# Conditioned gated feed-forward with ternary octonion-structured weights and residual add

A Trainium2 kernel in raw Bass, and a series of changes to it. Each change is traced through the code, then its result is given.

The kernel takes tiles of 256 token rows and works through twelve chunks per tile, four for each of three windows of hidden rows; the middle window (`MID`) uses half of the rows and handles 32 further ones in two extra `rest` passes. PE forms shared and own products of ternary weights with fp16 high and low operands in PSUM, and DVE adds the shared part (`p_sb`), multiplies gate by up half and makes the low parts. ACT applies Silu, copies up halves and splits the hidden values into `h_op` and `h_f`, Pool and DVE form the pair sums for z, and the down products are added to the residual. Each engine runs its own queue, and explicit semaphores with counts per chunk (`g_ready`, `u_ready`, `silu_ready`, `h_ready`, `h_hi_ready`, `h_copied`) order much of the reuse of banks and buffers.

## The inputs

The reference program's inputs, by name, type and shape:

~~~text
x: float32 [32, 64, 1024]
itok_B_0_15: int32 [32]
L0_cond_weights: float32 [16, 64, 64]
L0_ffn_w_gate: float32 [8, 341, 128]
L0_ffn_w_up: float32 [8, 341, 128]
L0_ffn_w_down: float32 [8, 128, 341]
~~~

## The kernel

This version passes the check below. Parts that the changes do not touch are left out, as marked.

~~~python
import itertools
from contextlib import ExitStack
import concourse.bass as bass
from concourse import mybir
ALU = mybir.AluOpType
ACT = mybir.ActivationFunctionType
F32 = mybir.dt.float32
F16 = mybir.dt.float16
BF16 = mybir.dt.bfloat16
I32 = mybir.dt.int32
AX = mybir.AxisListType
P = 128
TOK = 256
SUB = TOK // P
TRIPLES = [(1, 2, 3), (1, 4, 5), (1, 7, 6), (2, 4, 6), (2, 5, 7), (3, 4, 7), (3, 6, 5)]
GAM = (1, -1, 1, 1)
TAU = (-1, 1, -1, -1)
G2 = (-1, 1)
T2 = (-1, 1)
def octonion_signs():
    s = {(0, 0): 1}
    for i in range(1, 8):
        s[0, i] = 1
        s[i, 0] = 1
        s[i, i] = -1
    for a, b, c in TRIPLES:
        for x, y in ((a, b), (b, c), (c, a)):
            s[x, y] = 1
            s[y, x] = -1
    return [[s[i ^ k, i] for i in range(8)] for k in range(8)]
RHO = (1, 1, 1, 1, 1, 1, 1, -1)
KAPPA = (1, 1, 1, -1, 1, 1, 1, 1)
F_SIGN = {(0, 0): (1, 1, -1, 1), (0, 1): (1, -1, -1, -1), (1, 0): (-1, 1, 1, -1), (1, 1): (1, 1, -1, -1)}
def parity(n):
    return -1 if bin(n).count("1") % 2 else 1
def weight(*terms):
    return tuple(sorted(terms))
def plan():
    e = octonion_signs()
    part, q, pr, r = {}, {}, {}, {}
    for K in range(4):
        for p in range(4):
            a, b, c, d = e[K][p], e[K][p + 4], e[K + 4][p], e[K + 4][p + 4]
            A = K ^ p
            B = A + 4
# ... lines 46 to 53 left out
    for a in range(2):
        for b in range(2):
            X, Y = part[2 * a, 2 * b], part[2 * a, 2 * b + 1]
            Z, W = part[2 * a + 1, 2 * b], part[2 * a + 1, 2 * b + 1]
# ... lines 58 to 61 left out
            else:
                q[a, b] = weight((Y[0], T2[b] * Y[1]))
                pr[2 * a, b] = (weight(X, (Y[0], -T2[b] * Y[1])), 2 * b)
                pr[2 * a + 1, b] = (weight(W, (Y[0], -G2[a] * Y[1])), 2 * b + 1)
    for K in range(4):
        for h in range(2):
            total = {}
            def add(w, f, i):
                for j, s in w:
                    total[j, i] = total.get((j, i), 0) + s * f
            def add_s(w, f, p):
                add(w, f, p)
                add(w, f * TAU[p], p + 4)
            f = GAM[K] if h else 1
            g = G2[K // 2] if K % 2 else 1
            for b in range(2):
                add_s(q[K // 2, b], f * g, 2 * b)
# ... lines 79 to 97 left out
                        corr[h, v, p] = (K, weight((j + 4 * (h ^ v), 8 * e[K + 4 * h][p + 4 * v])))
            assert sorted(corr[h, v, p][0] for p in range(4)) == [0, 1, 2, 3]
    return corr
def build(nc, x, cond, cond_w, w_gate, w_up, w_down, out, count):
    NB, C, D = x.shape
    NQ = w_gate.shape[1]
    NT = NB * C // TOK
    BPT = TOK // C
    assert D == 8 * P and 2 * C == P and w_gate.shape == w_up.shape == w_down.shape == (P, NQ, 8, P)
    CHUNKS = [(K, w) for w in range(NQ) for K in range(4)]
    NC = len(CHUNKS)
    NU = NC // 2
    MID, HALF, REST = 1, P // 2, P // 4
    assert NQ == 3 and count // (8 * P) - 2 * P <= HALF + REST
    ROWS = [P, HALF + REST, P]
    NR = 2 * NQ
    NOP = 14
    TOP_Y = float(2 ** 14)
    TOP_H = float(2 ** 14)
    SQRT_SHIFT = float(2 ** 64)
    Y_AFTER = {0: 0, 1: 1, 2: 2, 3: 3}
    NORM_AFTER = 5
    SCALES_AFTER = 8
    Y_AT_FIRST = {(1, 1): 0, (2, 1): 1, (3, 0): 2, (3, 1): 3}
    NORM_AT_FIRST = (4, 1)
    TERN_AFTER = {1: (1, 1), 3: (0, 2), 5: (1, 2)}
    TABLE_AFTER = {0: (0, 1), 2: (1, 1), 4: (0, 2), 6: (1, 2)}
    DOWN_AFTER = {0: 0, 6: 1, 7: 2}
    SCALES_AFTER_FIRST = 4
    Z_LO_AFTER = {7: 0, 8: 1, 10: 2, 11: 3}
    Z_LO_AFTER_FIRST = {8: 0, 9: 1, 10: 2, 11: 3}
    CORR_AFTER = (8, 9, 10, 11)
    MIX_AT = [(c, half) for c in range(6, 12) for half in range(2)]
    Y_PIECES = [slice(0, 4), slice(4, 8), slice(8, 14)]
    NY = len(Y_PIECES)
    wq, wpr, wr = plan()
    corr = down_plan()
    def both(j, a, b):
        return weight((j, a), (j + 4, b))
# ... lines 137 to 142 left out
    NSLOT = len(slots)
    e_sign = octonion_signs()
    KINDS = [[(1, 1), (1, -1), (-1, 1)], [(1, 1), (-1, -1), (-1, 1)]]
    def direct_place(K, i):
        j = K ^ i
        return KINDS[j // 4].index((e_sign[K][i], e_sign[K + 4][i])), j
    NBUILD = 8
    xr = x.rearrange("b c t -> (b c) t")
    outr = out.rearrange("b c t -> (b c) t")
    with ExitStack() as ctx:
        def sb(name, shape, dt):
            return ctx.enter_context(nc.sbuf_tensor(name, shape, dt))
        def sem(name):
            return ctx.enter_context(nc.semaphore(name))
        table = [sb("gate_table", [P, NSLOT, NQ - 1, P], F16), sb("up_table", [P, NSLOT, NQ - 1, P], F16)]
        mid_table = sb("mid_table", [P, NSLOT, 2, HALF], F16)
        direct = sb("direct", [P, 3, 8, 2, 2, REST], F16)
        down_u = sb("down_u", [P, NQ, 2, 4, 2, P], F16)
# ... lines 161 to 163 left out
        y_sq = sb("y_sq", [P, 8, TOK], BF16)
        h_op = sb("h_op", [P, NC, 2, 2, TOK], F16)
        z_op = sb("z_op", [P, NR, 2, 4, TOK], F16)
        h_f = sb("h_f", [P, NC, 2, TOK], F32)
        h_pairs = sb("h_pairs", [P, 2, 2, TOK], F32)
        z_f = sb("z_f", [P, 4, TOK], F32)
# ... lines 170 to 183 left out
        ps = ctx.enter_context(nc.psum_tensor("ps", [P, 8, 512], F32))
# ... lines 185 to 187 left out
        def of_window(ap, n):
            return ap[:, n * raw_n:(n + 1) * raw_n].rearrange("p (j o) -> p j o", j=8)
# ... lines 190 to 196 left out
        def col(n, w=1):
            return small[:, n:n + w]
# ... lines 199 to 204 left out
        def of_tile(T, n):
            return col(24 + 16 * (T % 2) + n)
        def y_norm2(T):
            return of_tile(T, 0)
        def y_pow(T):
            return of_tile(T, 1)
        def y_down(T):
            return of_tile(T, 2)
        def y_up(T):
            return of_tile(T, 3)
        def h_bound(T):
            return of_tile(T, 4)
        def h_pow(T):
            return of_tile(T, 5)
        def h_up(T):
            return of_tile(T, 6)
        def gate_scale(T):
            return of_tile(T, 7)
        def up_scale(T):
            return of_tile(T, 8)
        def down_scale(T):
            return of_tile(T, 9)
        Q_BANK, Y_BANK = 6, 7
        def bank_r(s, m):
            return ps[:, 3 * s + m, :].rearrange("p (h t) -> p h t", h=2)
        def bank_pr(s):
            return ps[:, 3 * s + 2, :].rearrange("p (m t) -> p m t", m=2)
        bank_q = ps[:, Q_BANK, :].rearrange("p (m t) -> p m t", m=2)
        def bank_mid(K):
            return ps[:, (0, 3, 1, 4)[K], :].rearrange("p (h t) -> p h t", h=2)
        def bank_mid_pr(K):
            return ps[:, 3 * (K % 2) + 2, :].rearrange("p (i t) -> p i t", i=2)[:, K // 2]
        def mid_u(i):
            return ud_sb[:].rearrange("p s r h o -> p (s r h o)").rearrange("p (i a t) -> p i a t", i=2, a=2)[0:HALF, i % 2]
        def bank_rest(i):
            return ps[:, 3 * i, :].rearrange("p (k t) -> p k t", k=2)
        def bank_y(T, r):
            n = [Y_BANK, 0, 1, 2][r] if T == 0 else Y_BANK
            return ps[:, n, :].rearrange("p (i t) -> p i t", i=2)
        bank_norm = ps[:, Y_BANK, 0:TOK]
        def totals(m):
            return ps[:, Y_BANK, TOK:TOK + 1] if m == 2 else ps[:, 3 + m, 0:NQ]
        bank_mix = ps[:, Y_BANK, :].rearrange("p (r o) -> p r o", r=4)
        def down_banks(s):
            return {"c0": ps[:, 3 * s, :].rearrange("p (k o) -> p k o", k=4),
                    "c1": ps[:, 3 * s + 1, :].rearrange("p (k o) -> p k o", k=4),
                    "u0": ps[:, 3 * s + 2, :].rearrange("p (r h o) -> p r h o", r=2, h=2),
                    "u1": ps[:, Q_BANK + s, :].rearrange("p (r h o) -> p r h o", r=2, h=2)}
        gate_loaded = [sem(f"gate_loaded_{w}") for w in range(NQ)]
# ... lines 254 to 317 left out
        NS = 10
        z_dve = h_f[:, NC - 4:NC, 1, :]
        def z_of(k):
            return z_dve if k == NR - 1 else z_f[0:ROWS[k // 2]]
# ... lines 322 to 345 left out
        MIXES = [(w, h, v) for w in range(NQ) for h, v in F_SIGN]
# ... lines 347 to 359 left out
        def back(eng, T, s):
            n = SUB * T + s
            eng.wait_ge(c_added, n + 1)
            eng.wait_ge(wd_ready, n + 1)
            back_to_outputs(eng, s, 0).then_inc(w_added, 1)
            eng.wait_ge(w_added, n + 1)
            back_to_outputs(eng, s, 1).then_inc(o_ready, 1)
        def load_one_cond(eng, T, b):
            h = b % 2
            which = eng.value_load(idx_sb[0:1, T * BPT + b:T * BPT + b + 1], min_val=0, max_val=cond_w.shape[0] - 1)
            eng.dma_start(cond_bd[C * h:C * h + C, b // 2, C * h:C * h + C],
                          cond_w[bass.ds(which, 1), :, :].rearrange("a c d -> (a c) d")).then_inc(cond_loaded, 16)
# ... lines 372 to 374 left out
            def load_x(T):
                if T > 0:
                    sp.wait_ge(y_done, 4 * T)
                sp.dma_start(x_in[:], xr[T * TOK:(T + 1) * TOK, :].rearrange("(s p) t -> p s t", p=P)
                             ).then_inc(x_loaded, 16)
            def load_cond(T):
                for b in range(BPT):
                    load_one_cond(sp, T, b)
            def rows(T, s):
                return slice(T * TOK + s * P, T * TOK + (s + 1) * P)
            def load_residual(T, s):
                if T > 0:
                    sp.wait_ge(out_stored[s], 16 * T)
                sp.dma_start(o_sb[:, s, :], xr[rows(T, s), :]).then_inc(residual_loaded[s], 16)
            def store(T, s):
                sp.wait_ge(o_ready, SUB * T + s + 1)
                sp.dma_start(outr[rows(T, s), :], o_sb[:, s, :]).then_inc(out_stored[s], 16)
# ... lines 392 to 422 left out
        def _(pool):
# ... lines 424 to 429 left out
            for dst, value in ((ident, 1.0), (minus_ident, -1.0)):
                pool.affine_select(out=dst[:], in_=dst[:], compare_op=ALU.not_equal, fill=value, base=0,
                                   pattern=[[-1, P]], channel_multiplier=1).then_inc(ident_set, 1)
            def signed_add(dst, a, b, sign):
                return pool.tensor_tensor(dst, a, b, ALU.add if sign > 0 else ALU.subtract)
            def sum_y(T):
# ... lines 436 to 446 left out
            def round_of_z(T, k):
                n = (NR - 1) * T + k
                pool.wait_ge(h_copied, NC * T + 4 * (k // 2) + 4)
                if k // 2 == MID:
                    pool.wait_ge(rest_copied, 2 * T + 2)
                if n > 0:
                    pool.wait_ge(z_ready, n)
                pair_up(signed_add, k, h_pairs).then_inc(pairs_ready, 1)
                pool.wait_ge(pairs_ready, n + 1)
                if k > 0:
# ... lines 457 to 460 left out
                signed_add(z[:, 0:2], pairs[:, 0], pairs[:, 1], 1)
                signed_add(z[:, 2:4], pairs[:, 0], pairs[:, 1], -1).then_inc(z_ready, 1)
            pool.wait_ge(slots_built[0], NBUILD)
            sum_y(0)
# ... lines 465 to 483 left out
        def _(act):
            def copy_y(T, r):
                act.wait_ge(y_done, 4 * T + r + 1)
                if T > 0:
                    act.wait_ge(y_ready, NY * T)
                act.activation(y_f[:, 2 * r:2 * r + 2, :], bank_y(T, r), ACT.Copy).then_inc(y_copied, 1)
                if T > 0:
                    act.wait_ge(norm_done, T)
                act.activation(y_sq[:, 2 * r:2 * r + 2, :], bank_y(T, r), ACT.Square).then_inc(y_squared, 1)
            def y_hi(T):
                act.wait_ge(scales_set, NS * T + 5)
                if T > 0:
                    act.wait_ge(pr_done, NC * T)
                    act.wait_ge(up_done, NC * T)
                for i, ops in enumerate(Y_PIECES):
                    if i == NY - 1:
                        act.wait_ge(y_summed, 5 * T + 5)
                    act.activation(y_op[:, ops, 0, :], y_f[:, ops], ACT.Copy, scale=y_up(T)
                                   ).then_inc(y_hi_ready, 1)
            def split_h(T, c):
                n, s = NC * T + c, c % 2
                act.wait_ge(h_ready, n + 1)
                if T > 0 and c == 0:
                    act.wait_ge(down_u_done, SUB * T)
                if T == 0 and c % 4 == 0:
                    act.wait_ge(tern_ready[0], c // 4 + 1)
                    act.wait_ge(tern_ready[1], c // 4 + 1)
                mid = CHUNKS[c][1] == MID
                rows = slice(0, HALF) if mid else slice(0, P)
                bank = (bank_mid(CHUNKS[c][0]) if mid else bank_r(s, 0))[rows]
                act.activation(h_op[rows, c, :, 0, :], bank, ACT.Copy).then_inc(h_hi_ready, 1)
                if T > 0 and c % 4 == 0:
                    act.wait_ge(pairs_ready, (NR - 1) * (T - 1) + min(2 * (c // 4) + 2, NR - 1))
                    if c == NC - 4:
                        act.wait_ge(z_lo_ready, NR * T)
                act.activation(h_f[rows, c], bank, ACT.Copy).then_inc(h_copied, 1)
            def rest_silu(T, i):
                n = 2 * T + i
                act.wait_ge(rest_done, n + 1)
                act.wait_ge(h_ready, NC * T + 4 * MID + 3 + i)
                act.activation(mid_u(i), bank_rest(i)[HALF:P], ACT.Copy)
                gate = bank_rest(i)[0:HALF]
                act.activation(gate, gate, ACT.Silu, scale=gate_scale(T)[0:HALF]).then_inc(rest_silu_ready, 1)
            def split_rest(T, i):
                act.wait_ge(rest_h_ready, 2 * T + i + 1)
                slots_of_i = slice(4 * MID + 2 * i, 4 * MID + 2 * i + 2)
                for h in range(2):
                    last = act.activation(h_op[HALF:HALF + REST, slots_of_i, h, 0, :],
                                          bank_rest(i)[REST * h:REST * h + REST], ACT.Copy)
                last.then_inc(rest_hi_ready, 1)
                for h in range(2):
                    last = act.activation(h_f[HALF:HALF + REST, slots_of_i, h, :],
                                          bank_rest(i)[REST * h:REST * h + REST], ACT.Copy)
                last.then_inc(rest_copied, 1)
            def z_hi(T, k):
                if k == NR - 1:
                    act.wait_ge(z_ready_dve, T + 1)
                else:
                    act.wait_ge(z_ready, (NR - 1) * T + k + 1)
                if T == 0 and k % 2 == 0:
                    for m in range(2):
                        act.wait_ge(slots_built[m], NBUILD * min(NQ, k + 2))
                    if k > 0:
                        act.wait_ge(tern_ready[2], NQ)
                act.activation(z_op[0:ROWS[k // 2], k, 0], z_of(k), ACT.Copy).then_inc(z_hi_ready, 1)
            def first_tile_at(c, half):
                if (c, half) in MIX_AT:
                    mix_out(MIX_AT.index((c, half)))
                if (c, half) in Y_AT_FIRST:
                    copy_y(1, Y_AT_FIRST[c, half])
            def chunk(T, c):
                n, u, s = NC * T + c, NU * T + c // 2, c % 2
                K, w = CHUNKS[c]
                if s == 0:
                    act.wait_ge(q_done, u + 1)
                    if n > 0:
                        act.wait_ge(p_ready, n)
                    if w == MID:
                        act.activation(q_sb[:, K // 2], bank_q[:, K // 2], ACT.Copy).then_inc(q_copied, 1)
                    else:
                        act.activation(q_sb[:], bank_q, ACT.Copy).then_inc(q_copied, 1)
                if c == 4 * (MID + 1):
                    split_rest(T, 1)
                elif c > 0 and (w != MID or K == 0):
                    split_h(T, c - 1)
                if T == 0:
                    first_tile_at(c, 0)
                act.wait_ge(g_ready, n + 1)
                if w == MID:
                    if T > 0 and K == 0:
                        act.wait_ge(wd_ready, SUB * T)
                    act.wait_ge(h_ready, n - 1)
                    act.activation(mid_u(K), bank_mid(K)[HALF:P], ACT.Copy).then_inc(u_ready, 1)
                    gate = bank_mid(K)[0:HALF]
                    act.activation(gate, gate, ACT.Silu, scale=gate_scale(T)[0:HALF]).then_inc(silu_ready, 1)
                    if K > 0:
                        split_h(T, c - 1)
                else:
                    act.activation(bank_r(s, 0), bank_r(s, 0), ACT.Silu, scale=gate_scale(T)).then_inc(silu_ready, 1)
                if T == 0:
                    first_tile_at(c, 1)
            def copy_down(T, s):
                n = SUB * T + s
                act.wait_ge(down_u_done, n + 1)
                act.wait_ge(scales_set, NS * (T + 1))
                if T > 0:
                    act.wait_ge(wd_ready, n - 1)
                act.activation(ud_sb[:, s], down_banks(s)["u1"], ACT.Copy, scale=down_scale(T)).then_inc(ud_ready, 1)
            def mix_out(i):
                w, h, v = MIXES[i]
                act.wait_ge(down_mixed, i + 1)
                act.activation(down_u[:, w, v, :, h, :], bank_mix, ACT.Copy).then_inc(down_u_ready, 1)
            def sum_abs(n, src, size, dst):
                if n > 0:
                    act.wait_ge(abs_summed, n)
                act.activation(junk[:, 0:size], src, ACT.Abs, accum_out=dst).then_inc(abs_summed, 1)
            def sum_abs_of(m, w):
                act.wait_ge((gate_loaded, up_loaded)[m][w], 16)
                sum_abs(NQ * m + w, raw[m][w].rearrange("p j o -> p (j o)"), raw_n, abs_sum[m][:, w:w + 1])
# ... lines 603 to 621 left out
            for T in range(NT):
                for c in range(NC):
                    chunk(T, c)
                    if T == 0 and c in CORR_AFTER:
                        act.wait_ge(tern_ready[2], NQ)
                        i = per_chunk * CORR_AFTER.index(c)
# ... lines 628 to 648 left out
        def _(dve):
            def signed_add(dst, a, b, sign):
                return dve.tensor_tensor(dst, a, b, ALU.add if sign > 0 else ALU.subtract)
            def scales(m):
                dve.wait_ge(totals_ready, m + 1)
                src = totals(m)
                if m < 2:
                    dve.tensor_reduce(total[m], src, AX.X, ALU.add).then_inc(total_ready, 1)
                    dve.wait_ge(total_ready, m + 1)
                    src = total[m]
                for dst, f in ((scale[m], 1.0), (half[m], 0.5), (minus_half[m], -0.5)):
                    dve.tensor_scalar(dst, src, f / count, None, ALU.mult).then_inc(scale_ready, 1)
            def scales_of_ffn():
                dve.wait_ge(scale_ready, 6)
                dve.tensor_scalar(bound_scale, scale[0], scale[1], float(D), ALU.mult, ALU.mult).then_inc(
                    fixed_scales, 1)
                dve.tensor_scalar(up_top, scale[1], TOP_H, None, ALU.mult).then_inc(fixed_scales, 1)
            def scale_of_down():
                dve.wait_ge(scale_ready, 9)
                dve.tensor_scalar(down_top, scale[2], 0.25 / TOP_H, None, ALU.mult).then_inc(fixed_scales, 1)
            def ternary(m, w, dst, src, n):
                dve.wait_ge(scale_ready, 3 * (m + 1))
                dve.tensor_scalar(dst, src, minus_half[m], None, ALU.is_lt).then_inc(compared, 1)
                dve.wait_ge(compared, n + 1)
                dve.scalar_tensor_tensor(out=dst, in0=src, scalar=half[m], in1=dst, op0=ALU.is_gt,
                                         op1=ALU.subtract).then_inc(tern_ready[m], 1)
            def build_table(m, w):
                t, built = tern[m][w], slots_built[m]
                rows = slice(0, HALF) if w == MID else slice(0, P)
                def to(a, n):
                    return mid_table[:, a:a + n, m, :] if w == MID else table[m][:, a:a + n, w // 2, :]
                dve.wait_ge(tern_ready[m], w + 1)
                signed_add(to(0, 4), t[:, 0:4, rows], t[:, 4:8, rows], 1).then_inc(built, 1)
                signed_add(to(4, 4), t[:, 0:4, rows], t[:, 4:8, rows], -1).then_inc(built, 1)
                signed_add(to(14, 2), t[:, 4:7:2, rows], t[:, 1:8:6, rows], 1).then_inc(built, 1)
                signed_add(to(16, 2), t[:, 4:7:2, rows], t[:, 1:8:6, rows], -1).then_inc(built, 1)
                dve.tensor_scalar(to(18, 2), t[:, 4:8:3, rows], 1.0, None, ALU.mult).then_inc(built, 1)
                dve.tensor_scalar(to(20, 1), t[:, 4:5, rows], -1.0, None, ALU.mult).then_inc(built, 1)
                dve.wait_ge(built, NBUILD * w + 2)
                dve.tensor_scalar(to(8, 3), to(1, 3), -1.0, None, ALU.mult).then_inc(built, 1)
                dve.tensor_scalar(to(11, 3), to(5, 3), -1.0, None, ALU.mult).then_inc(built, 1)
                if w == MID:
                    for h in range(2):
                        for high in range(2):
                            src = t[:, 4 * (h ^ high):4 * (h ^ high) + 4, HALF:HALF + REST]
                            signs = [kind[h] for kind in KINDS[high]]
                            for sign in (1, -1):
# ... lines 696 to 698 left out
                                dve.tensor_scalar(dst, src.rearrange("p (a j) o -> p a j o", a=1).broadcast_to(
                                    [P, len(kinds), 4, REST]), float(sign), None, ALU.mult).then_inc(direct_built, 1)
            def scales_of_tile(T):
                y_scales(T)
                h_scales(T)
                scale_down(T)
            def y_scales(T):
# ... lines 706 to 711 left out
                dve.wait_ge(scales_set, n + 2)
                dve.tensor_scalar(y_down(T), y_pow(T), SQRT_SHIFT / TOP_Y, 2.0 ** -64, ALU.mult, ALU.max
                                  ).then_inc(scales_set, 1)
                dve.wait_ge(scales_set, n + 3)
                dve.reciprocal(y_up(T), y_down(T)).then_inc(scales_set, 1)
                dve.tensor_scalar(gate_scale(T), y_down(T), scale[0], None, ALU.mult).then_inc(scales_set, 1)
            def h_scales(T):
                n = NS * T
                dve.wait_ge(fixed_scales, 2)
                dve.tensor_scalar(h_bound(T), y_norm2(T), bound_scale, 2.0 ** -100, ALU.mult, ALU.max
                                  ).then_inc(scales_set, 1)
                dve.wait_ge(scales_set, n + 6)
# ... lines 724 to 727 left out
                dve.wait_ge(scales_set, n + 8)
                dve.tensor_scalar(up_scale(T), y_down(T), up_top, h_up(T), ALU.mult, ALU.mult
                                  ).then_inc(scales_set, 1)
            def scale_down(T):
                dve.wait_ge(fixed_scales, 3)
                dve.tensor_scalar(down_scale(T), h_pow(T), down_top, None, ALU.mult).then_inc(scales_set, 1)
            def y_lo(T, pieces=range(NY)):
                dve.wait_ge(scales_set, NS * T + 5)
                for i in pieces:
                    ops = Y_PIECES[i]
                    dve.wait_ge(y_hi_ready, NY * T + i + 1)
                    dve.scalar_tensor_tensor(out=y_op[:, ops, 1, :], in0=y_f[:, ops], scalar=y_up(T),
                                             in1=y_op[:, ops, 0, :], op0=ALU.mult, op1=ALU.subtract
                                             ).then_inc(y_ready, 1)
            def h_lo(T, c):
                n, s = NC * T + c, c % 2
                dve.wait_ge(h_hi_ready, n + 1)
                dve.wait_ge(h_copied, n + 1)
                mid = CHUNKS[c][1] == MID
                rows = slice(0, HALF) if mid else slice(0, P)
                bank = (bank_mid(CHUNKS[c][0]) if mid else bank_r(s, 0))[rows]
                dve.tensor_tensor(h_op[rows, c, :, 1, :], bank, h_op[rows, c, :, 0, :], ALU.subtract
                                  ).then_inc(h_lo_ready, 1)
            def rest_h(T, i):
                dve.wait_ge(rest_silu_ready, 2 * T + i + 1)
                gate = bank_rest(i)[0:HALF]
                dve.scalar_tensor_tensor(out=gate, in0=mid_u(i), scalar=up_scale(T)[0:HALF], in1=gate,
                                         op0=ALU.mult, op1=ALU.mult).then_inc(rest_h_ready, 1)
            def rest_lo(T, i):
                dve.wait_ge(rest_copied, 2 * T + i + 1)
                slots_of_i = slice(4 * MID + 2 * i, 4 * MID + 2 * i + 2)
                for h in range(2):
                    last = dve.tensor_tensor(h_op[HALF:HALF + REST, slots_of_i, h, 1, :],
                                             bank_rest(i)[REST * h:REST * h + REST],
                                             h_op[HALF:HALF + REST, slots_of_i, h, 0, :], ALU.subtract)
                last.then_inc(rest_lo_ready, 1)
            def z_lo(T, k):
                dve.wait_ge(z_hi_ready, NR * T + k + 1)
                dve.tensor_tensor(z_op[0:ROWS[k // 2], k, 1], z_of(k), z_op[0:ROWS[k // 2], k, 0],
                                  ALU.subtract).then_inc(z_lo_ready, 1)
            def last_round_of_z(T):
                dve.wait_ge(h_copied, NC * (T + 1))
                dve.wait_ge(h_ready, NC * (T + 1))
                pair_up(signed_add, NR - 1, pu_sb).then_inc(pairs_ready_dve, 1)
                dve.wait_ge(pairs_ready_dve, T + 1)
                signed_add(z_dve[:, 0:2], pu_sb[:, 0], pu_sb[:, 1], 1)
                signed_add(z_dve[:, 2:4], pu_sb[:, 0], pu_sb[:, 1], -1).then_inc(z_ready_dve, 1)
            def add_p(dst, bank, m, K):
                pm = p_sb[:, m:m + 1, :]
                if GAM[K] > 0:
                    return dve.tensor_tensor(dst, bank, pm.broadcast_to([P, 2, TOK]), ALU.add)
                signed_add(dst[:, 0], bank[:, 0], p_sb[:, m], 1)
                return signed_add(dst[:, 1], bank[:, 1], p_sb[:, m], -1)
            def mid_h(T, c):
                n, K = NC * T + c, CHUNKS[c][0]
                dve.wait_ge(silu_ready, n + 1)
                dve.wait_ge(u_ready, n + 1)
                gate = bank_mid(K)[0:HALF]
                dve.scalar_tensor_tensor(out=gate, in0=mid_u(K), scalar=up_scale(T)[0:HALF], in1=gate,
                                         op0=ALU.mult, op1=ALU.mult).then_inc(h_ready, 1)
            def mid_chunk(T, c):
                n, u = NC * T + c, NU * T + c // 2
                K, bank = CHUNKS[c][0], bank_mid(CHUNKS[c][0])
                dve.wait_ge(q_copied, u + 1)
                dve.wait_ge(pr_done, n + 1)
                if K == 0:
                    dve.wait_ge(u_ready, n)
                else:
                    dve.wait_ge(g_ready, n)
                p = p_sb[:, 0]
                signed_add(p, bank_mid_pr(K), q_sb[:, K // 2], G2[K // 2] if K % 2 else 1).then_inc(p_ready, 1)
                if K == 0:
                    h_lo(T, c - 1)
                dve.wait_ge(p_ready, n + 1)
                dve.wait_ge(gate_done, n + 1)
                dve.wait_ge(up_done, n + 1)
                add_p(bank, bank, 0, K).then_inc(g_ready, 1)
                if K > 0:
                    mid_h(T, c - 1)
                if K > 1:
                    h_lo(T, c - 2)
            def chunk(T, c):
                if CHUNKS[c][1] == MID:
                    mid_chunk(T, c)
                    return
                n, u = NC * T + c, NU * T + c // 2
                K, s = CHUNKS[c][0], c % 2
                dve.wait_ge(q_copied, u + 1)
                dve.wait_ge(pr_done, n + 1)
                if c == 4 * (MID + 1):
                    dve.wait_ge(g_ready, n)
                elif n > 0:
                    dve.wait_ge(u_ready, n)
                if T > 0 and c == 0:
                    dve.wait_ge(z_ready_dve, T)
                signed_add(p_sb, bank_pr(s), q_sb[:], G2[K // 2] if K % 2 else 1).then_inc(p_ready, 1)
                if c == 4 * (MID + 1):
                    rest_lo(T, 1)
                elif c > 0:
                    h_lo(T, c - 1)
                dve.wait_ge(p_ready, n + 1)
                dve.wait_ge(gate_done, n + 1)
                add_p(bank_r(s, 0), bank_r(s, 0), 0, K).then_inc(g_ready, 1)
                dve.wait_ge(up_done, n + 1)
                if n > 0:
                    dve.wait_ge(h_ready, n)
                add_p(u_sb[:], bank_r(s, 1), 1, K).then_inc(u_ready, 1)
                if c == 0:
                    dve.wait_ge(scales_set, NS * T + 9)
                dve.wait_ge(silu_ready, n + 1)
                dve.wait_ge(u_ready, n + 1)
                dve.scalar_tensor_tensor(out=bank_r(s, 0), in0=u_sb[:], scalar=up_scale(T), in1=bank_r(s, 0),
                                         op0=ALU.mult, op1=ALU.mult).then_inc(h_ready, 1)
            def add_down(T, s, halves=(0, 1)):
                n = SUB * T + s
                dve.wait_ge(scales_set, NS * (T + 1))
                dve.wait_ge(residual_loaded[s], 16 * (T + 1))
                dve.wait_ge(down_c_done, n + 1 + (halves[0] if T == NT - 1 else 0))
                o = o_sb[:, s, :].rearrange("p (h k o) -> p h k o", h=2, k=4)
                for h in halves:
                    last = dve.scalar_tensor_tensor(out=o[:, h], in0=down_banks(s)[f"c{h}"], scalar=down_scale(T),
                                                    in1=o[:, h], op0=ALU.mult, op1=ALU.add)
                last.then_inc(c_added, 1)
            def mix_down(T, s):
                n = SUB * T + s
                dve.wait_ge(down_u_done, n + 1)
                dve.wait_ge(ud_ready, n + 1)
                if T > 0:
                    dve.wait_ge(o_ready, n - 1)
                for k1 in range(2):
                    last = dve.scalar_tensor_tensor(out=wd_sb[:, s, k1], in0=down_banks(s)["u0"],
                                                    scalar=down_scale(T), in1=ud_sb[:, s], op0=ALU.mult,
                                                    op1=ALU.subtract if k1 else ALU.add)
                last.then_inc(wd_ready, 1)
            n_tern = itertools.count()
            def ternary_of(m, w):
                ternary(m, w, tern[m][w], raw[m][w], next(n_tern))
# ... lines 865 to 879 left out
            for T in range(NT):
                for c in range(NC):
                    chunk(T, c)
                    if T == 0 and c == 0:
                        scales(2)
                        scale_of_down()
                        scale_down(0)
                    if T == 0:
                        if c in TERN_AFTER:
                            ternary_of(*TERN_AFTER[c])
                        if c in TABLE_AFTER:
                            build_table(*TABLE_AFTER[c])
                        if c in DOWN_AFTER:
                            w = DOWN_AFTER[c]
                            ternary(2, w, tern_down[:, w], raw_down[w], next(n_tern))
                    if T == 0 and c == SCALES_AFTER_FIRST:
                        scales_of_tile(1)
                    if c == 4 * MID + 3:
                        mid_h(T, c)
                        h_lo(T, c - 1)
                        h_lo(T, c)
                        rest_h(T, 0)
                        rest_lo(T, 0)
                        rest_h(T, 1)
                    z_after = Z_LO_AFTER if T > 0 else Z_LO_AFTER_FIRST
                    if c in z_after:
                        z_lo(T, z_after[c])
                    if T > 0 and T + 1 < NT and c == SCALES_AFTER:
                        scales_of_tile(T + 1)
                h_lo(T, NC - 1)
                last_round_of_z(T)
                for k in range(len(Z_LO_AFTER), NR):
                    z_lo(T, k)
                if T + 1 < NT:
                    y_lo(T + 1)
# ... lines 915 to 919 left out
            T = NT - 1
# ... lines 921 to 923 left out
            dve.wait_ge(residual_loaded[1], 16 * NT)
            dve.wait_ge(wd_ready, SUB * NT)
            back_to_outputs(dve, 1, 0).then_inc(o_mixed, 1)
            dve.wait_ge(o_mixed, 1)
# ... lines 928 to 932 left out
        def _(pe):
            def sum_abs(m):
                pe.wait_ge(abs_summed, (NQ, 2 * NQ - 1, 2 * NQ)[m])
                if m == 1:
                    pe.wait_ge(abs_summed_dve, 1)
                pe.matmul(totals(m), ones[:], abs_sum[m], start=True, stop=True).then_inc(totals_ready, 1)
# ... lines 939 to 971 left out
            def row_norms(T):
                pe.wait_ge(y_squared, 4 * T + 4)
                for i in range(8):
                    mm = pe.matmul(bank_norm, ones_bf[:], y_sq[:, i, :], start=(i == 0), stop=(i == 7))
                mm.then_inc(norm_done, 1)
            def group(dst, m, q, terms):
                for i, (slot, op) in enumerate(terms):
                    weights = mid_table[:, slot] .rearrange("p m o -> p (m o)") if q == MID else table[m][:, slot, q // 2, :]
                    for e in range(2):
                        mm = pe.matmul(dst, weights, y_op[:, op, e, :],
                                       start=(i == 0 and e == 0), stop=(i == len(terms) - 1 and e == 1))
                return mm
            def shared_pair(T, c):
                K, q = CHUNKS[c]
                u = NU * T + c // 2
                if u > 0:
                    pe.wait_ge(q_copied, u)
                if T > 0 and c == 0:
                    pe.wait_ge(ud_ready, SUB * (T - 1) + 1)
                for m in [K // 2] if q == MID else range(2):
                    mm = group(bank_q[:, m], m, q, [(slots[wq[K // 2, b]], 12 + b) for b in range(2)])
                mm.then_inc(q_done, 1)
            def shared(T, c):
                K, q = CHUNKS[c]
                n, s = NC * T + c, c % 2
                if n >= 2:
                    pe.wait_ge(p_ready, n - 1)
                if T > 0 and c < 2:
                    pe.wait_ge(wd_ready, SUB * (T - 1) + c + 1)
                terms = [(slots[wpr[K, b][0]], 8 + wpr[K, b][1]) for b in range(2)]
                if q == MID:
# ... lines 1003 to 1007 left out
            def mid_own(T, c):
                n, K = NC * T + c, CHUNKS[c][0]
                if K < 2:
                    pe.wait_ge(h_lo_ready, n - 1)
                    pe.wait_ge(h_copied, n - 1)
                else:
                    pe.wait_ge(u_ready, n - 3)
                for h in range(2):
                    mm = group(bank_mid(K)[:, h], None, MID, [(slots[wr[h, K, p][0]], wr[h, K, p][1]) for p in range(4)])
                    mm.then_inc(up_done if h else gate_done, 1)
            def direct_weights(K, i):
                kind, j = direct_place(K, i)
                return direct[:, kind, j].rearrange("p m h o -> p (m h o)")
            def rest(T, i):
                pe.wait_ge(h_lo_ready, NC * T + 4 * MID + i + 1)
                pe.wait_ge(h_copied, NC * T + 4 * MID + i + 1)
                if T == 0:
                    pe.wait_ge(direct_built, 16)
# ... lines 1026 to 1031 left out
            def own(T, c):
# ... lines 1033 to 1037 left out
                if 0 <= c - 4 * (MID + 1) < 2:
                    pe.wait_ge(rest_lo_ready, 2 * T + c - 4 * (MID + 1) + 1)
                    pe.wait_ge(rest_copied, 2 * T + c - 4 * (MID + 1) + 1)
                if T > 0 and c < 2:
                    pe.wait_ge(c_added, SUB * (T - 1) + c + 1)
                for m in range(2):
                    if n >= 2:
# ... lines 1045 to 1047 left out
                        else:
                            pe.wait_ge(u_ready, n - 1)
                    if T == 0 and c % 4 == 0:
                        pe.wait_ge(slots_built[m], NBUILD * (q + 1))
# ... lines 1052 to 1074 left out
            def first_tile_at(c, half):
                if (c, half) in MIX_AT:
                    mix(MIX_AT.index((c, half)))
                if (c, half) in Y_AT_FIRST:
                    y_round(1, Y_AT_FIRST[c, half])
                if (c, half) == NORM_AT_FIRST:
                    row_norms(1)
            def down_c_of(w, halves=(0, 1)):
                for p in range(4):
                    for v in range(2):
                        for e in range(2):
                            for h in halves:
                                yield (f"c{h}", corr[h, v, p][0], h_op[0:ROWS[w], 4 * w + p, v, e],
                                       down_c[0:ROWS[w], w, v, p, h])
            def down_u_of(w):
                for v in range(2):
                    for e in range(2):
                        for r in range(4):
                            yield f"u{r // 2}", r % 2, z_op[0:ROWS[w], 2 * w + v, e, r], down_u[0:ROWS[w], w, v, r]
            def down_part(s, products, first, last, names=("c0", "c1", "u0", "u1")):
                banks = down_banks(s)
                products = list(products)
                begun = set() if first else set(names)
                ends = {bank: i for i, (bank, *_) in enumerate(products)}
                for i, (bank, place, operand, weights) in enumerate(products):
                    mm = pe.matmul(banks[bank][:, place], operand[:, P * s:P * s + P], weights,
                                   start=(bank not in begun), stop=(last and i == ends[bank]), skip_group_check=True)
                    begun.add(bank)
                return mm
            def down_banks_free(T, s):
                done = NC * (T + 1)
                pe.wait_ge(rest_lo_ready, 2 * (T + 1))
                pe.wait_ge(h_lo_ready, done - 1 + s)
                pe.wait_ge(h_copied, done - 1 + s)
                pe.wait_ge(u_ready, done - 1 + s)
                pe.wait_ge(p_ready, done - 1 + s)
            def last_down(T):
                n = NR * T
# ... lines 1113 to 1178 left out
_INS = ["x", "itok_B_0_15", "L0_cond_weights", "L0_ffn_w_gate", "L0_ffn_w_up", "L0_ffn_w_down"]
def kernel(**inputs):
# ... lines 1181 to 1184 left out
    def in_windows(a, axis):
        n = a.shape[axis]
        pad = [(0, 0)] * 3
        pad[axis] = (0, -n % P)
        a = _np.pad(a, pad)
        return a.reshape(*a.shape[:axis], -1, P, *a.shape[axis + 1:]).take([0, 2, 1], axis)
# ... lines 1191 to 1197 left out
    for name in _INS:
        a = _np.ascontiguousarray(inputs[name])
        arrays[f"in_{name}_dram"] = a
        args.append(nc.dram_tensor(f"in_{name}_dram", a.shape, _mybir.dt.from_np(a.dtype), kind="ExternalInput").ap())
    args.append(nc.dram_tensor("out_dram", inputs["x"].shape, F32, kind="ExternalOutput").ap())
# ... lines 1203 to 1206 left out
~~~

## The check

Each version is built for the chip and then run in the instruction-level simulator with its race detector on. The run must end, and the outputs must be finite and agree with the reference within bounds. A version can fail by a data race (a PSUM bank conflict among them), a semaphore race, a deadlock, NaN or inf, wrong values, a read of memory that it has not written, or a refusal by the build. The simulator fills memory that was never written with NaN and refuses most reads of bytes that still belong to an earlier tile.

## Change 1, to the kernel above

~~~diff
--- before.py
+++ after.py
@@ -520,8 +520,11 @@
             def rest_silu(T, i):
                 n = 2 * T + i
                 act.wait_ge(rest_done, n + 1)
-                act.wait_ge(h_ready, NC * T + 4 * MID + 3 + i)
-                act.activation(mid_u(i), bank_rest(i)[HALF:P], ACT.Copy)
+                if i == 0:
+                    act.wait_ge(g_ready, NC * T + 8)
+                else:
+                    act.wait_ge(h_ready, NC * T + 8)
+                act.activation(pu_sb[0:HALF, i], bank_rest(i)[HALF:P], ACT.Copy)
                 gate = bank_rest(i)[0:HALF]
                 act.activation(gate, gate, ACT.Silu, scale=gate_scale(T)[0:HALF]).then_inc(rest_silu_ready, 1)
             def split_rest(T, i):
@@ -564,7 +567,7 @@
                         act.activation(q_sb[:], bank_q, ACT.Copy).then_inc(q_copied, 1)
                 if c == 4 * (MID + 1):
                     split_rest(T, 1)
-                elif c > 0 and (w != MID or K == 0):
+                elif c > 0:
                     split_h(T, c - 1)
                 if T == 0:
                     first_tile_at(c, 0)
~~~

The change makes `rest_silu` wait on `g_ready` or `h_ready` and copy its up half into `pu_sb` rather than `mid_u(i)`, and makes `split_h(T, c - 1)` run before the `g_ready` wait for every chunk after the first, window 2's first excepted. Two things are to be checked: whether `rest_h` reads the buffer that `rest_silu` fills, and whether `split_h` runs exactly once per chunk.

`rest_silu` copies the up half of `bank_rest(i)` into `pu_sb[0:HALF, i]`, while `rest_h` keeps `in0=mid_u(i)`, a view of `ud_sb`. That view holds what `mid_u(K)` received for K = 2 and 3, so the rest rows get a wrong factor. In tile 0 this fault lies behind `g_ready` at 8, and DVE's chunk 6 needs `q_copied` at 4 from ACT's chunk 6, so chunk 5 is met first.

In ACT's `chunk(0, 5)`, K is 1. `elif c > 0:` calls `split_h(0, 4)`, and `if K > 0:` after the Silu calls it again; both write `h_op[0:64, 4, :, 0, :]`. Between them ACT waits for `g_ready` at 6 and `h_ready` at 4, and the second call asks again for `h_ready` at 5. DVE raises these from earlier ACT chunks and from PE work that asks `h_lo_ready` and `h_copied` at most at 4. The waiter on `h_hi_ready` at 5, `h_lo(0, 4)`, stands in DVE's chunk 6.

No wait therefore makes the first write complete before the second: the two race on `h_op`. The surplus increments of `h_hi_ready` and `h_copied` would also release later waits early.

Verdict: it fails with a data race.

Result: the version failed with a data race.

~~~text
RaceCondition: Single-core race (core 0)
WRITE(h_op) without proper synchronization with prior op WRITE(h_op) which is Activation instruction #49, but this WRITE is only synchronized with Activation instructions through #48.
Prior Instruction I-1346 : ACT Activation wait:S[up_tern_ready]>=2 out=[dt.float16@h_op_set+4096:[[12288, 64], [512, 2], [1, 256]]] in=[dt.float32@ps_set:[[4096, 64], [1, 512]], 0, 1, 0] func=ActivationFunctionType.Copy  update:S[h_hi_ready]++1
Current Instruction I-1355 : ACT Activation wait:S[up_tern_ready]>=2 out=[dt.float16@h_op_set+4096:[[12288, 64], [512, 2], [1, 256]]] in=[dt.float32@ps_set:[[4096, 64], [1, 512]], 0, 1, 0] func=ActivationFunctionType.Copy  update:S[h_hi_ready]++1
~~~

## Change 2, to the kernel above

~~~diff
--- before.py
+++ after.py
@@ -520,8 +520,11 @@
             def rest_silu(T, i):
                 n = 2 * T + i
                 act.wait_ge(rest_done, n + 1)
-                act.wait_ge(h_ready, NC * T + 4 * MID + 3 + i)
-                act.activation(mid_u(i), bank_rest(i)[HALF:P], ACT.Copy)
+                if i == 0:
+                    act.wait_ge(g_ready, NC * T + 8)
+                else:
+                    act.wait_ge(h_ready, NC * T + 8)
+                act.activation(pu_sb[0:HALF, i], bank_rest(i)[HALF:P], ACT.Copy)
                 gate = bank_rest(i)[0:HALF]
                 act.activation(gate, gate, ACT.Silu, scale=gate_scale(T)[0:HALF]).then_inc(rest_silu_ready, 1)
             def split_rest(T, i):
@@ -564,20 +567,16 @@
                         act.activation(q_sb[:], bank_q, ACT.Copy).then_inc(q_copied, 1)
                 if c == 4 * (MID + 1):
                     split_rest(T, 1)
-                elif c > 0 and (w != MID or K == 0):
+                elif c > 0:
                     split_h(T, c - 1)
                 if T == 0:
                     first_tile_at(c, 0)
                 act.wait_ge(g_ready, n + 1)
                 if w == MID:
-                    if T > 0 and K == 0:
-                        act.wait_ge(wd_ready, SUB * T)
-                    act.wait_ge(h_ready, n - 1)
-                    act.activation(mid_u(K), bank_mid(K)[HALF:P], ACT.Copy).then_inc(u_ready, 1)
+                    act.wait_ge(h_ready, n)
+                    act.activation(u_sb[0:HALF], bank_mid(K)[HALF:P], ACT.Copy).then_inc(u_ready, 1)
                     gate = bank_mid(K)[0:HALF]
                     act.activation(gate, gate, ACT.Silu, scale=gate_scale(T)[0:HALF]).then_inc(silu_ready, 1)
-                    if K > 0:
-                        split_h(T, c - 1)
                 else:
                     act.activation(bank_r(s, 0), bank_r(s, 0), ACT.Silu, scale=gate_scale(T)).then_inc(silu_ready, 1)
                 if T == 0:
@@ -751,7 +750,7 @@
             def rest_h(T, i):
                 dve.wait_ge(rest_silu_ready, 2 * T + i + 1)
                 gate = bank_rest(i)[0:HALF]
-                dve.scalar_tensor_tensor(out=gate, in0=mid_u(i), scalar=up_scale(T)[0:HALF], in1=gate,
+                dve.scalar_tensor_tensor(out=gate, in0=pu_sb[0:HALF, i], scalar=up_scale(T)[0:HALF], in1=gate,
                                          op0=ALU.mult, op1=ALU.mult).then_inc(rest_h_ready, 1)
             def rest_lo(T, i):
                 dve.wait_ge(rest_copied, 2 * T + i + 1)
@@ -778,13 +777,6 @@
                     return dve.tensor_tensor(dst, bank, pm.broadcast_to([P, 2, TOK]), ALU.add)
                 signed_add(dst[:, 0], bank[:, 0], p_sb[:, m], 1)
                 return signed_add(dst[:, 1], bank[:, 1], p_sb[:, m], -1)
-            def mid_h(T, c):
-                n, K = NC * T + c, CHUNKS[c][0]
-                dve.wait_ge(silu_ready, n + 1)
-                dve.wait_ge(u_ready, n + 1)
-                gate = bank_mid(K)[0:HALF]
-                dve.scalar_tensor_tensor(out=gate, in0=mid_u(K), scalar=up_scale(T)[0:HALF], in1=gate,
-                                         op0=ALU.mult, op1=ALU.mult).then_inc(h_ready, 1)
             def mid_chunk(T, c):
                 n, u = NC * T + c, NU * T + c // 2
                 K, bank = CHUNKS[c][0], bank_mid(CHUNKS[c][0])
@@ -794,18 +786,17 @@
                     dve.wait_ge(u_ready, n)
                 else:
                     dve.wait_ge(g_ready, n)
-                p = p_sb[:, 0]
-                signed_add(p, bank_mid_pr(K), q_sb[:, K // 2], G2[K // 2] if K % 2 else 1).then_inc(p_ready, 1)
-                if K == 0:
-                    h_lo(T, c - 1)
+                signed_add(p_sb[:, 0], bank_mid_pr(K), q_sb[:, K // 2], G2[K // 2] if K % 2 else 1).then_inc(p_ready, 1)
+                h_lo(T, c - 1)
                 dve.wait_ge(p_ready, n + 1)
                 dve.wait_ge(gate_done, n + 1)
                 dve.wait_ge(up_done, n + 1)
                 add_p(bank, bank, 0, K).then_inc(g_ready, 1)
-                if K > 0:
-                    mid_h(T, c - 1)
-                if K > 1:
-                    h_lo(T, c - 2)
+                dve.wait_ge(silu_ready, n + 1)
+                dve.wait_ge(u_ready, n + 1)
+                gate = bank[0:HALF]
+                dve.scalar_tensor_tensor(out=gate, in0=u_sb[0:HALF], scalar=up_scale(T)[0:HALF], in1=gate,
+                                         op0=ALU.mult, op1=ALU.mult).then_inc(h_ready, 1)
             def chunk(T, c):
                 if CHUNKS[c][1] == MID:
                     mid_chunk(T, c)
@@ -815,7 +806,7 @@
                 dve.wait_ge(q_copied, u + 1)
                 dve.wait_ge(pr_done, n + 1)
                 if c == 4 * (MID + 1):
-                    dve.wait_ge(g_ready, n)
+                    dve.wait_ge(rest_h_ready, 2 * (T + 1))
                 elif n > 0:
                     dve.wait_ge(u_ready, n)
                 if T > 0 and c == 0:
@@ -895,8 +886,6 @@
                     if T == 0 and c == SCALES_AFTER_FIRST:
                         scales_of_tile(1)
                     if c == 4 * MID + 3:
-                        mid_h(T, c)
-                        h_lo(T, c - 1)
                         h_lo(T, c)
                         rest_h(T, 0)
                         rest_lo(T, 0)
~~~

The change finishes each middle chunk before the next, with its up half in `u_sb`, and passes the rest rows' up half through `pu_sb`, removing `mid_h`. Two things are to be checked: whether `pu_sb` and `u_sb` are rewritten only after their last readers finish, and whether every wait in the new order of `split_h`, `h_lo` and `rest_h` can be met without a circle.

`last_round_of_z(T - 1)` reads `pu_sb`, and DVE waits for `z_ready_dve` at T in `chunk(T, 0)`. `rest_silu` writes `pu_sb[0:HALF, i]` after `g_ready` (i = 0) or `h_ready` (i = 1) reaches 12T+8; `mid_chunk(T, 7)` raises the first after its read of `p_sb` and the second after its read of `u_sb`. `rest_h` reads the same slice, and chunk 8 waits for `rest_h_ready` at 2(T+1) before it writes `p_sb` or `u_sb`. ACT's copy into `u_sb[0:HALF]` waits for `h_ready` at n, the finished product of the chunk before. Each rewrite follows its last reader.

Take chunk 5 of tile 0. DVE ended chunk 4 with `h_ready` at 5. `split_h(0, 4)` needs that and raises `h_hi_ready` and `h_copied` to 5 for `h_lo(0, 4)`. PE's `mid_own` asks `h_lo_ready` only at 4. DVE raises `g_ready` to 6, ACT then `u_ready` and `silu_ready`, DVE then `h_ready`. Chunks 6 and 7 step alike, with `mid_own` asking `u_ready` at 3 and 4. `rest` asks `h_lo_ready` and `h_copied` at 5 and 6, `rest_silu` asks for 8, and `split_h(0, 7)`, which `h_lo(0, 7)` needs, asks `h_ready` at 8, all raised before DVE waits in `h_lo(0, 7)`. No circle closes.

Verdict: it passes the check.

Result: the version passed the check.

## Change 3, to the kernel above

~~~diff
--- before.py
+++ after.py
@@ -815,7 +815,7 @@
                 dve.wait_ge(q_copied, u + 1)
                 dve.wait_ge(pr_done, n + 1)
                 if c == 4 * (MID + 1):
-                    dve.wait_ge(g_ready, n)
+                    dve.wait_ge(rest_h_ready, 2 * (T + 1))
                 elif n > 0:
                     dve.wait_ge(u_ready, n)
                 if T > 0 and c == 0:
~~~

The change makes `chunk`, at the first chunk of the last window, wait for `rest_h_ready` at `2 * (T + 1)` instead of `g_ready` at `n` before it writes `p_sb`. Two things are to be checked: whether that count implies that the previous chunk's `add_p` has finished reading `p_sb`, and whether it is reached by work queued before this wait.

Chunk 7 has K = 3, and its `add_p(bank, bank, 0, K)` reads `p_sb` and raises `g_ready` to 12T+8. ACT waits for that count before it raises `u_ready` and `silu_ready`, which `mid_h(T, 7)` needs before it raises `h_ready` to 12T+8. `rest_silu(T, 1)` waits for exactly that count, and `rest_h(T, 1)` waits for `rest_silu_ready` at 2T+2. `rest_h` raises `rest_h_ready` twice per tile, so 2(T+1) includes `rest_h(T, 1)`, and the read of `p_sb` ended before it. The half `p_sb[:, 1]` was last read by chunk 3's add into `u_sb`, which `mid_chunk(T, 4)` awaited with `u_ready` at 12T+4.

`rest_h(T, 0)`, `rest_lo(T, 0)` and `rest_h(T, 1)` stand in the block `if c == 4 * MID + 3:`, after `chunk(T, 7)` and before `chunk(T, 8)`. The Trainium skill's PSUM page states that VectorE's queue is strict FIFO. DVE thus reaches the new wait only after `rest_h(T, 1)` has met its own wait and been issued, and its completion needs nothing queued later. `rest_lo(T, 1)` follows the wait and does not feed the count, so no circle arises.

Verdict: it passes the check.

Result: the version passed the check.
